# A change to a kernel

A Trainium2 kernel in raw Bass. Each change is traced through the code before it is run; then its result is given, and at the end why.

## The inputs

From the reference program:

~~~python
kernel_name = 'mk_seq_preln_d1_jaxref_r4_9ed6d1'
_drawn_inputs = setup_inputs
def setup_inputs(seed: int=0):
    np.random.seed(seed)
    _w = jnp.asarray
    def _L0_attn_setup():
        import jax, jax.numpy as jnp
        import numpy as np
        DIM = 256
        HEADS = 16
        DIM_HEAD = 64
        DIM_INNER = HEADS * DIM_HEAD
        def rms_norm(x, gamma):
            eps = 1e-12
            norm = jnp.maximum(jnp.linalg.norm(x, axis=-1, keepdims=True), eps)
            return x / norm * x.shape[-1] ** 0.5 * (gamma + 1.0)
        key = jax.random.key(seed)
        k1, k2, k3 = jax.random.split(key, 3)
        x = jax.random.normal(k1, (2, 512, DIM), dtype=jnp.float32)
        gamma = jnp.zeros((DIM,), dtype=jnp.float32)
        w_qkv = jax.random.normal(k2, (DIM, DIM_INNER * 3), dtype=jnp.float32) * DIM ** (-0.5)
        w_out = jax.random.normal(k3, (DIM_INNER, DIM), dtype=jnp.float32) * DIM_INNER ** (-0.5)
        return {'x': x, 'gamma': gamma, 'w_qkv': w_qkv, 'w_out': w_out}
    _L0_attn_in = _L0_attn_setup()
    def _L0_ffn_setup():
        import jax, jax.numpy as jnp
        import numpy as np
        NUM_EXPERTS = 8
        TOP_K = 2
        key = jax.random.key(seed)
        ks = jax.random.split(key, 4)
        B, S, H, F = (4, 1024, 256, 1024)
        x = jax.random.normal(ks[0], (B, S, H), dtype=jnp.float32)
        router_w = jax.random.normal(ks[1], (H, NUM_EXPERTS), dtype=jnp.float32) * 0.02
        w1 = jax.random.normal(ks[2], (H, F), dtype=jnp.float32) * 0.02
        b1 = jnp.zeros((F,), dtype=jnp.float32)
        w2 = jax.random.normal(ks[3], (F, H), dtype=jnp.float32) * 0.02
        b2 = jnp.zeros((H,), dtype=jnp.float32)
        return {'x': x, 'router_w': router_w, 'w1': w1, 'b1': b1, 'w2': w2, 'b2': b2}
    _L0_ffn_in = _L0_ffn_setup()
    _d = {'L0_attn_x': _L0_attn_in['x'], 'L0_attn_gamma': _L0_attn_in['gamma'], 'L0_attn_w_qkv': _L0_attn_in['w_qkv'], 'L0_attn_w_out': _L0_attn_in['w_out'], 'L0_ffn_router_w': _L0_ffn_in['router_w'], 'L0_ffn_w1': _L0_ffn_in['w1'], 'L0_ffn_b1': _L0_ffn_in['b1'], 'L0_ffn_w2': _L0_ffn_in['w2'], 'L0_ffn_b2': _L0_ffn_in['b2']}
    _x0 = _d['L0_attn_x']
    _d['L0_attn_x'] = jax.random.normal(jax.random.fold_in(jax.random.key(seed), 1), (8, 512, 256), dtype=_x0.dtype)
    del _x0
    return _d
def setup_inputs(seed=0):
    import zlib
    import numpy as np
    out = dict(_drawn_inputs(seed))
    spreads = {'L0_attn_gamma': (0.0, 0.416), 'L0_ffn_b1': (0.0, 0.1), 'L0_ffn_b2': (0.0, 0.1)}
    factors = {'L0_ffn_router_w': 8.0}
    for name, (base, spread) in spreads.items():
        noise = np.random.default_rng([zlib.crc32(name.encode()), seed]).standard_normal(out[name].shape)
        drawn = base * np.exp(spread * noise) if base else spread * noise
        out[name] = jnp.asarray(drawn.astype(out[name].dtype))
    for name, factor in factors.items():
        out[name] = (out[name] * factor).astype(out[name].dtype)
    return out
~~~

## The kernel

This version passes the check below. Parts that the changes do not touch are left out, as marked.

~~~python
from contextlib import ExitStack
import concourse.bass as bass
from concourse import mybir
F32 = mybir.dt.float32
F32R = mybir.dt.float32r
ALU = mybir.AluOpType
ACT = mybir.ActivationFunctionType
AX = mybir.AxisListType
P = 128
B, SEQ, D = 8, 512, 256
HEADS, DH = 16, 64
INNER = HEADS * DH
FF = 1024
EXPERTS = 8
TT = SEQ // P
KT = D // P
FT = FF // P
PAIRS = HEADS // 2
NPAIR = B * PAIRS
NHEAD = B * HEADS
NUNIT = 2 * NHEAD
SPB = 2 * HEADS
# ... lines 23 to 28 left out
LAST_LN_SLOT = NUNIT
SPLIT_STEP = 13
FIRST_STEP = -10
LAST_STEP = NUNIT // 2 + 1
STEPS = NUNIT // 2
SPB_STEPS = SPB // 2
FIRST_SLOT = LN_SLOT - SPB
LAST_SLOT = NUNIT + 3
UP_SLOT = NUNIT
TAIL_UPS = 4
QUAD = 32
WARM = {FIRST_STEP: 12, -3: 1}
PS_SCORE = (0, 2)
PS_PT = (4, 6)
PS_FIRST = {("xt", 0): 6, ("xt", 1): 7, ("k", 0): 4, ("q", 0): 6, ("q", 1): 4, ("k", 1): 5, ("v", 0, 0): 4, ("v", 0, 1): 5}
PS_Q_FIRST = 5
PS_UP = (0, 1)
# ... lines 46 to 52 stand in the diff
    return PS_PT[0] + PS_PT[1] - odd_banks(step)
def tile_banks(n):
    return odd_banks((n + 3) // 2) if n % 2 else even_banks((n + 2) // 2)
def value_bank(pair, h):
    step = 2 * pair + 3
    return even_banks(step) if h else odd_banks(step) + 1
def plan_aux():
    plan, index, bank_of = {}, {}, []
    for step in range(FIRST_STEP, LAST_STEP + 1):
        blocks = []
        if step == -4:
            blocks += [(7, "xt", 0), (8, "xt", 1)]
        if step == -3:
            blocks += [(1, "k", 0), (9, "q", 0)]
        if step == 0:
            blocks += [(5, "v", 0, 0), (6, "v", 0, 1)]
        if step % 2 == 0 and step // 2 + 1 in range(1, NPAIR):
            blocks += [(1, "q", step // 2 + 1), (3 if step else 4, "k", step // 2 + 1)]
        if step % 4 == 3 and (step + 1) // 4 in range(1, NPAIR // 2):
            blocks.append((1, "v", (step + 1) // 4, 0))
        if step % 4 == 1 and step // 4 in range(1, NPAIR // 2):
            blocks.append((1, "v", step // 4, 1))
        for quarter in range(NPAIR // 2 - 1):
            since = step - (4 * quarter + 8)
# ... lines 77 to 83 stand in the diff
            bank_of.append(PS_FIRST[tuple(task)] if tuple(task) in PS_FIRST else by_place[place])
            plan.setdefault(step, []).append((index[tuple(task)], place, *task))
    last_out = []
    for tile in range(TT):
        task = ("out", NPAIR // 2 - 1, tile)
        index[task] = len(index)
        bank_of.append(PS_LAST_OUT[tile])
        last_out.append((index[task], 0, *task))
    return plan, index, bank_of, last_out
def layer_kernel(nc, x, gamma_cols, w_qkv, w_out, router_w, w1, b1_cols, w2, b2_rows, ident, out):
    aux_at, aux_index, bank_of, last_out = plan_aux()
    out_tasks = [task for task in aux_index if task[0] == "out"]
    other_tasks = [task for task in aux_index if task[0] != "out"]
    x_v = x.rearrange("b (p t) d -> b p t d", t=TT)
    out_v = out.rearrange("b (p t) d -> b p t d", t=TT)
    blocks_dram = nc.dram_tensor("blocks_scratch", (2 * B - 1, P, TT, D), F32, kind="Internal").ap()
    x1_dram = nc.dram_tensor("x1_scratch", (B, P, TT, D), F32, kind="Internal").ap()
# ... lines 101 to 105 left out
    with ExitStack() as ctx:
# ... lines 107 to 110 left out
        ps = ctx.enter_context(nc.psum_tensor("ps", [P, 8, 512], F32))
# ... lines 112 to 114 left out
        w2s = [w[:, KT * FF:KT * FF + FT * D].rearrange("p (k n) -> p k n", k=FT) for w in wbig]
# ... lines 116 to 118 left out
        b1_sb = sb("b1_sb", [P, FT], F32)
# ... lines 120 to 128 left out
        xres = sb("xres", [P, TT, D], F32)
# ... lines 130 to 150 left out
        f_x1 = [prob[:, 2, :].rearrange("p (t d) -> p t d", t=TT), xres[:, :, :]]
# ... lines 152 to 156 left out
        def hidden(part, f):
            assert (STEPS - 2) % NHALF == 0
# ... lines 159 to 212 left out
        s_prob = sem("probabilities_normalised")
# ... lines 214 to 217 left out
        s_halves = sem("halves_out_copied")
# ... lines 219 to 222 left out
        s_auxfull = sem("aux_block_in_psum")
        s_auxhi = sem("aux_hi_done")
        s_aux = sem("aux_block_done")
        s_added = sem("output_block_added")
        s_x1 = sem("x1_stored")
# ... lines 228 to 236 left out
        s_gelu = sem("gelu_done")
# ... lines 238 to 251 left out
        def added_no(quarter, part):
            return out_tasks.index(("out", quarter, part)) + 1
# ... lines 254 to 276 left out
        POOL_CHUNKS = (0, 1, 2, 3, 4, 5, 6, 7, 8, 9)
        POOL_HI = (1, 2, 3, 4, 5, 6, 7, 8)
# ... lines 279 to 282 left out
        first_stage.append(xres[:, 0:2, :])
# ... lines 284 to 298 left out
        def wait_weight_split(eng, i):
            if i in POOL_CHUNKS:
                eng.wait_ge(s_wlo_pool, POOL_CHUNKS.index(i) + 1)
            else:
                eng.wait_ge(s_wlo, i + 1 - sum(j < i for j in POOL_CHUNKS))
        def load_weight(sp, i):
            if nth_in_stage[i]:
                wait_weight_split(sp, max(j for j in range(i) if stage_of[j] == stage_of[i]))
            elif stage_of[i] == 1:
                sp.wait_ge(s_auxfull, aux_index[("xt", KT - 1)] + 1)
            if loads_of[i] == 1:
                sp.dma_start(weight_stage(i), weight_chunk(i)[0]).then_inc(s_wload[stage_of[i]], 16)
                return
            for k in range(KT):
                sp.dma_start(weight_stage(i)[:, k], weight_chunk(i)[0][:, k]).then_inc(s_wload[stage_of[i]], 16)
        def weight_slots(slot):
            return slot_of_chunks.get(slot, [])
        def ln_task(slot):
            if slot < FIRST_SLOT + SPB // 2:
                return (0, slot - FIRST_SLOT) if 0 <= slot - FIRST_SLOT < 9 else None
            b, rel = divmod(slot, SPB)
# ... lines 320 to 326 stand in the diff
        def early_blocks(step):
            return [block for block in aux_of(step)[0] if block[1:3] != (3, "k")]
        def pair_at(step):
            pair, odd = divmod(step - 3, 2)
            return pair if not odd and 0 <= pair < NPAIR else None
        def halves_of(pair):
            first = 2 * pair % NHALF
            return (slice(0, 3, 2), True) if first == 2 else (slice(first, first + 2), False)
        def pair_tokens(pair, tile):
            tile = (tile + 2) % TT if halves_of(pair)[1] else tile
            return slice(tile * P, (tile + 1) * P)
        def turned_blocks(step):
            return [block for block in aux_of(step)[1] if block[2] == "xt"]
        def late_blocks(step):
            return [block for block in aux_at.get(step, [])
                    if block[1:3] == (3, "k") or block[1] > 3 and block[2] != "xt"]
        def odd_tiles(n):
# ... lines 344 to 355 left out
        def _(sp):
# ... lines 357 to 368 left out
            def regroup(pair):
                if pair >= 1:
                    sp.wait_ge(s_att, pair)
                for h, dst in ((0, (att_hi_v, att_lo_v)), (1, (att_lo_v, att_hi_v))):
                    sp.wait_ge(s_halves, 2 * pair + h + 1)
# ... lines 374 to 376 left out
            def load_input(m):
                source = x_v[m] if m < B else x1_dram[m - B]
# ... lines 379 to 389 left out
            def load_x1(c):
                sp.dma_start(f_x1[c % 2], x1_dram[c]).then_inc(s_fx1[c % 2], 16)
            for slot in range(FIRST_SLOT, LAST_SLOT + 1):
                b, rel = divmod(slot, SPB)
                if slot == UP_SLOT + 1:
                    sp.wait_ge(s_pt, 2 * NUNIT - 2)
                    load_x1(0)
                if rel == 24:
# ... lines 398 to 401 left out
                    if b + 2 >= B:
                        sp.wait_ge(s_x1, 16 * (b + 3 - B))
# ... lines 404 to 409 left out
                if rel % 4 == 3 and 0 <= pair < NPAIR:
                    regroup(pair)
                if rel == 23 and 0 <= b < B:
                    spread_input(b + 1)
                if rel == 13 and 1 <= b < B:
                    sp.wait_ge(s_added, added_no(4 * b - 1, 1))
                    sp.dma_start(x1_dram[b - 1], xres[:, :, :]).then_inc(s_x1, 16)
                if rel == 14 and 0 <= b < B:
                    if b >= 1:
                        sp.wait_ge(s_x1, 16 * b)
                    else:
                        sp.wait_ge(s_first_lo_pool, 2)
                    sp.dma_start(xres[:, :, :], x_v[b]).then_inc(s_xres, 16)
                if rel == 20 and 0 <= b < B:
# ... lines 424 to 426 left out
                        load_weight(sp, i + 1)
            def spread_logits(c):
                sp.wait_ge(s_flt, c + 1)
                if c >= 1:
                    sp.wait_ge(s_frs, c)
                blocks = r_blocks[:, :, 0:2 * EXPERTS].rearrange("p (t g) e -> p g t e", t=TT)
                for g in range(P // QUAD):
                    sp.dma_start(r_parts[g * QUAD:(g + 1) * QUAD], blocks[:, g]).then_inc(s_frt, 16)
            def store_out(c, part):
                pieces = 2 if c == B - 1 and part == 1 else 1
                for i in range(pieces):
                    sp.wait_ge(s_fo, 2 * c + part + 1 + i)
                    tiles = slice(2 * part + i, 2 * part + i + 2 // pieces)
                    sp.dma_start(out_v[c][:, tiles], f_o[:, c % 2, tiles]).then_inc(s_out[c % 2], 16)
            sp.wait_ge(s_pv, STEPS)
            spread_input(B + 1)
            sp.dma_start(b2_sb[:, :], b2_rows).then_inc(s_b2, 16)
# ... lines 444 to 459 stand in the diff
                store_out(c, 1)
                if c + 2 < B:
                    sp.wait_ge(s_base, c + 1)
                    load_x1(c + 2)
            sp.wait_ge(s_out[0], 32 * (B // 2))
            sp.wait_ge(s_out[1], 32 * (B // 2) + 16)
        @block.tensor
        def _(pe):
            def products(dst, stationary, moving, first, last):
                terms = [(0, 0), (1, 0), (0, 1)]
                for n, (i, j) in enumerate(terms):
                    ins = pe.matmul(dst, stationary[i], moving[j], start=first and n == 0,
                                    stop=last and n == len(terms) - 1)
                return ins
            def scores(n):
                pair, tile = divmod(n, TT)
                if n == 0:
                    pe.wait_ge(s_auxhi, aux_index[("k", 0)] + 1)
# ... lines 478 to 484 left out
                if n % 2 == 0:
                    for block in aux_of(n // 2 - 1)[0]:
                        if block[1:3] == (2, "out"):
                            pe.wait_ge(s_added, added_no(*block[3:]))
# ... lines 489 to 495 left out
                        pe.matmul(ps[:, PS_SCORE[n % 2] + h, :], part[rows, q_part, q0:q0 + P], part[rows, k_part, :],
                                  start=q_part == QH, stop=False)
                if n == 0:
                    pe.wait_ge(s_aux, done_no("k", 0))
                for h in range(2):
                    rows = slice(h * DH, (h + 1) * DH)
                    pe.matmul(ps[:, PS_SCORE[n % 2] + h, :], part[rows, QH, q0:q0 + P], part[rows, KL, :],
                              start=False, stop=True).then_inc(s_score, 1)
            def transpose_prob(n):
                bank = tile_banks(n)
                step = (n + 3) // 2 if n % 2 else (n + 2) // 2
                projected = [block[2:] for block in aux_of(step - 1)[0] if block[2] in "qkv"]
                valued = pair_at(step - 1)
                if step % 2:
                    if n % 2 and n >= 3:
                        pe.wait_ge(s_ptlo, 2 * (n - 1) + 2)
                    elif n >= 2:
                        if projected:
# ... lines 514 to 519 stand in the diff
                    elif n % 2 and projected:
                        pe.wait_ge(s_aux, done_no(*projected[-1]))
                    elif n >= 2:
                        pe.wait_ge(s_ptlo, 2 * (n - 2) + 2)
                    if valued is not None:
                        pe.wait_ge(s_halves, 2 * valued + (1 if n % 2 else 2))
                for a in range(2 * TT):
                    if a % TT == 0:
                        pe.wait_ge(s_prob, 2 * n + a // TT + 1)
                    for r in range(2):
                        rows = slice(r * DH, (r + 1) * DH)
                        ins = pe.transpose(ps[:, bank + r, a * DH:(a + 1) * DH],
                                           prob[rows, n % NPROB, a * P:(a + 1) * P], identity[rows, rows])
                        if a == 2 * TT - 1:
                            ins.then_inc(s_pt, 1)
            def weighted_values(pair):
                quad = pair // 2
                pe.wait_ge(s_aux, done_no("v", quad, 1))
                for h in range(2):
                    pe.wait_ge(s_ptlo, 2 * min(TT * pair + TT + h, NUNIT))
                    if pair == NPAIR - 1:
                        pe.wait_ge(s_added, added_no(NPAIR // 2 - 2, 1))
# ... lines 542 to 547 left out
            def first_product(dst, base, queries):
                for i, j in ((0, 0), (1, 0), (0, 1)):
# ... lines 550 to 553 left out
                    for k in range(KT):
                        if j == 0:
                            pe.wait_ge(s_auxhi, aux_index[("xt", k)] + 1)
# ... lines 557 to 568 left out
            def aux(step, block_no, place, kind, *args):
# ... lines 570 to 611 left out
                        pe.wait_ge(s_first_lo_pool, 2)
                    elif quad < PAIRS // 2:
                        wait_weight_split(pe, 2 * quad - 1)
                    for t in range(2):
                        c = (2 * part + t) * P
                        for k in range(KT):
                            ins = products(bank[:, t * D:(t + 1) * D], [v[:, k, c:c + P] for v in xT],
                                           [w[:, k, base:base + 4 * DH] for w in wqkv], k == 0, k == KT - 1)
                elif kind == "out":
                    quarter, part = args
                    wait_weight_split(pe, 6 if quarter < 2 else 7)
                    if part == 0:
                        pe.wait_ge(s_att, 2 * quarter + 2)
                    for i in range(2):
                        for pair in (2 * quarter, 2 * quarter + 1):
                            ins = products(bank[:, i * D:(i + 1) * D],
                                           [a[:, pair % NATT, pair_tokens(pair, 2 * part + i)] for a in attT],
# ... lines 629 to 636 stand in the diff
                        ins = products(ps[:, aux_bank(block_no), 0:D],
                                       [a[:, pair % NATT, pair_tokens(pair, tile)] for a in attT],
                                       [w[:, pair % PAIRS, :] for w in wout], pair % 2 == 0, pair % 2 == 1)
                        if pair == NPAIR - 1:
                            ins.then_inc(s_auxfull, 1)
            def wait_x2_split(c):
                if c == 0:
                    pe.wait_ge(s_xlo, B)
                else:
                    pe.wait_ge(s_fxtlo, c)
            def route(c):
                wait_x2_split(c)
                if c >= 1:
                    pe.wait_ge(s_flt, c)
                else:
                    pe.wait_ge(s_exp, 2 * NUNIT)
                for k in range(KT):
                    for part in range(2):
                        ins = pe.matmul(ps[0:2 * EXPERTS, PS_ROUTER, :], rw_parts[:, k, :],
                                        f_xT[part][c % 2][:, k, :], start=k == 0 and part == 0,
                                        stop=k == KT - 1 and part == 1)
                ins.then_inc(s_frm, 1)
            def up(c, f):
                n = c * FT + f
                if n == 0:
                    wait_x2_split(0)
                    wait_weight_split(pe, 9)
# ... lines 664 to 669 stand in the diff
                ins.then_inc(s_up, 1)
            def down(c, tile):
                part, t = divmod(tile, 2)
                if c >= 1 and t == 0:
                    pe.wait_ge(s_fo, 2 * (c - 1) + part + 1)
                for f in range(FT):
                    if tile == 0:
                        pe.wait_ge(s_hlo, c * FT + f + 1)
                    ins = products(ps[:, down_bank(c, tile), t * D:(t + 1) * D],
                                   [hidden(i, f)[:, tile * P:(tile + 1) * P] for i in range(2)],
                                   [w[:, f, :] for w in w2s], f == 0, f == FT - 1)
                if t == 1 or tile == TT - 2 and c == B - 1:
                    ins.then_inc(s_down, 1)
            def keep_warm(count):
                for n in range(count):
                    pe.matmul(ps[:, PS_SCORE[1], :], pT[0][:, 0, 0, 0:P], pT[0][:, 0, 0:2, :], start=True, stop=True)
            SCORE_TILES = {1: (4,), 2: (5,)}
            pe.wait_ge(s_warm, 1)
            for step in range(FIRST_STEP, LAST_STEP + 1):
                keep_warm(WARM.get(step, 0))
                first, rest = aux_of(step)
                tail = 2 * step - UP_SLOT
                if 0 <= 2 * step - 3 < NUNIT:
                    transpose_prob(2 * step - 3)
                for n in SCORE_TILES.get(step, (2 * step, 2 * step + 1)):
                    if 0 <= n < NUNIT:
# ... lines 696 to 707 stand in the diff
                    weighted_values(pair_at(step))
                for block_of_aux in rest:
                    aux(step, *block_of_aux)
                    if step == 0 and block_of_aux[2] == "k":
                        scores(2)
                        transpose_prob(0)
                    if step == 0 and block_of_aux[2:] == ("v", 0, 0):
                        scores(3)
                if 0 <= tail < TAIL_UPS and step < LAST_STEP:
                    up(0, tail + 1)
            route(0)
# ... lines 719 to 733 stand in the diff
        def _(act):
            def aux_hi(block_no, place, kind, *args):
                if kind == "out":
                    return
                if (kind, *args) == ("q", 0):
                    act.wait_ge(s_q_first_full, 1)
                else:
                    act.wait_ge(s_auxfull, block_no + 1)
                bank = ps[:, aux_bank(block_no), :]
                if kind == "xt":
                    k, = args
                    act.wait_ge(s_gain, 1)
                    ins = act.activation(xT[0][:, k, :], bank, ACT.Copy, scale=gain[:, k:k + 1])
                elif kind == "q":
                    pair, = args
                    if pair >= 2:
                        act.wait_ge(s_score, 2 * TT * (pair - 1))
                    start = P if pair == 0 else 0
                    if start:
                        act.activation(nat[:, 0, QH, 0:start], ps[:, PS_Q_FIRST, 0:start], ACT.Copy, scale=SCALE)\
                            .then_inc(s_q_first_hi, 1)
                        act.wait_ge(s_auxfull, block_no + 1)
# ... lines 756 to 786 left out
                    act.activation(prob[:, n % NPROB, j * SEQ:(j + 1) * SEQ],
                                   ps[:, PS_SCORE[n % 2] + j, :], ACT.Exp,
                                   bias=negmax[:, n % 4, j:j + 1], accum_out=rowsum[:, n % 4, j:j + 1])\
                        .then_inc(s_exp, 1)
            def copy_halves(pair, h):
                act.wait_ge(s_pv, 2 * pair + h + 1)
                if h == 0 and pair >= 1:
                    act.wait_ge(s_merge, 64 * pair)
                act.activation(halves_out[:, h, :], ps[:, value_bank(pair, h), :], ACT.Copy).then_inc(s_halves, 1)
            def gelu(n):
                act.wait_ge(s_up, n + 1)
                if n >= 3:
                    act.wait_ge(s_hlo, n - 2)
                act.activation(f_h[n % 3], ps[:, PS_UP[n % 2], :], ACT.Gelu_apprx_tanh,
                               bias=b1_sb[:, n % FT:n % FT + 1]).then_inc(s_gelu, 1)
            def split_weights(slot):
                for g in {FIRST_SLOT + 2: (0,), -7: (1, 2)}.get(slot, ()):
# ... lines 804 to 813 stand in the diff
                    if step == 1 and block_of_aux[2:] == ("v", 0, 0):
                        transposed_hi(0)
                        exp(2)
                    aux_hi(*block_of_aux)
                if step == 1:
                    exp(3)
                if pair_at(step - 1) is not None:
                    copy_halves(pair_at(step - 1), 1)
                if 0 <= 2 * step - 3 < NUNIT:
                    transposed_hi(2 * step - 3)
                if 0 <= 2 * step - 2 < NUNIT and step != 1:
                    transposed_hi(2 * step - 2)
                split_weights(2 * step)
                if step == LAST_STEP:
                    split_weight(10)
                if 0 <= 2 * step < NUNIT and step != 1:
                    exp(2 * step)
                for block_of_aux in early_blocks(step):
# ... lines 832 to 837 stand in the diff
                    aux_hi(*block_of_aux)
                if 0 <= 2 * step + 1 < NUNIT and step != 1:
                    exp(2 * step + 1)
                if 0 <= 2 * step - UP_SLOT < TAIL_UPS:
                    gelu(2 * step + 1 - UP_SLOT)
                split_weights(2 * step + 1)
            copy_halves(NPAIR - 1, 0)
            copy_halves(NPAIR - 1, 1)
            def router_exp(c):
                act.wait_ge(s_frs, c + 1)
                act.activation(r_exp[:, :, :], r_shift[:, :, :], ACT.Exp).then_inc(s_fre, 1)
            for c in range(B):
                for f in range(TAIL_UPS if c == 0 else 0, FT):
                    gelu(c * FT + f)
                    if c == 0 and f == TT:
                        split_weight(11)
                    if f == (TT - 1 if c else FT - 1) and c + 1 < B:
# ... lines 855 to 860 left out
        def _(pool):
            pool.memset(halves[:, :], -0.5).then_inc(s_half, 1)
            pool.wait_ge(s_half, 1)
            def powers(n, tiles=slice(0, TT)):
                pool.wait_ge(s_var, n + 1)
                pool.tensor_tensor(ln_scale[:, tiles], ln_var[:, tiles], halves[:, tiles], ALU.pow).then_inc(s_pow, 1)
            def times(dst, src, scalar):
                return pool.tensor_scalar(dst, src, scalar, 1.0, ALU.mult, ALU.mult)
            def hidden_hi(n):
                c, f = divmod(n, FT)
                pool.wait_ge(s_gelu, n + 1)
                if c == 0 and f in (0, TT):
                    pool.wait_ge(s_pv, 2 * NPAIR - 2 if f == 0 else 2 * NPAIR)
                if c >= 1 and f == 0:
                    pool.wait_ge(s_down, 2 * c)
                pool.tensor_scalar(hidden(0, f), f_h[n % 3], 1.0, 1.0, ALU.mult, ALU.mult)\
                    .then_inc(s_hhi, 1)
            def split_weight(i):
                hi_part, lo_part = weight_chunk(i)[1]
# ... lines 880 to 886 stand in the diff
            def normalise_prob(n):
                pool.wait_ge(s_inv, n + 1)
                for j in range(2):
                    p = prob[:, n % NPROB, j * SEQ:(j + 1) * SEQ]
                    times(p, p, rowinv[:, n % 4, j:j + 1]).then_inc(s_prob, 1)
            def attention_out(pair):
                pool.wait_ge(s_merge, 64 * (pair + 1))
                pool.tensor_tensor(att_hi_v[:, :], att_hi_v[:, :], att_lo_v[:, :], ALU.add).then_inc(s_head, 1)
                pool.wait_ge(s_head, pair + 1)
                if pair >= NATT:
                    pool.wait_ge(s_auxfull, aux_index[("out", (pair - NATT) // 2, 1)] + 1)
                times(attT[0][:, pair % NATT, :], att_hi_v[:, :], 1.0).then_inc(s_atthi, 1)
                pool.wait_ge(s_atthi, pair + 1)
                pool.tensor_tensor(attT[1][:, pair % NATT, :], att_hi_v[:, :], attT[0][:, pair % NATT, :],
                                   ALU.subtract).then_inc(s_att, 1)
            def input_hi(m):
                pool.wait_ge(s_spread, N_SPREAD * m)
                pool.wait_ge(s_auxfull, aux_index[("v", 4 * m - 1, 1)] + 1)
                for k in range(KT):
                    times(by_group(xT[0])[:, k], xn_turned[:, k], gain[:, k:k + 1] if m < B else 1.0).then_inc(s_xhi, 1)
            for step in range(FIRST_STEP, LAST_STEP + 1):
                if step == -4:
                    pool.wait_ge(s_xn_first, TT)
                    for g in (1, 2):
                        pool.wait_ge(s_first_hi, g + 1)
                        pool.tensor_tensor(first_parts[g][1], first_stage[g], first_parts[g][0], ALU.subtract)\
                            .then_inc(s_first_lo_pool, 1)
                if 0 <= 2 * step - 1 < NUNIT:
                    normalise_prob(2 * step - 1)
                task = ln_task(2 * step - 1)
                if 2 * step - 1 == LAST_LN_SLOT + 1:
                    powers(B + 2)
                elif task == (0, 4):
                    powers(0, slice(0, 2))
# ... lines 921 to 945 stand in the diff
        def _(dve):
            chain = [0]
            def link(ins):
                chain[0] += 1
                ins.then_inc(s_dve, 1)
                dve.wait_ge(s_dve, chain[0])
            dve.memset(pT[0][:, 0, 0:2, :].bitcast(F32), 0.0).then_inc(s_warm, 1)
            def statistics_step(src, t, first, last, variance, op):
                ins = dve.bn_stats(ln_stats[:, t, :], src)
                if t == last:
                    link(ins)
                    for tile in range(first, last + 1):
                        ins = dve.bn_aggr(ln_mv[:, tile, :], ln_stats[:, tile, :])
                    link(ins)
                    tiles = slice(first, last + 1)
                    dve.tensor_scalar(ln_var[:, tiles], ln_mv[:, tiles, 1], variance, None, op).then_inc(s_var, 1)
            def attention_statistics(src, t, first, last):
# ... lines 963 to 972 left out
            def aux_done(block_no, place, kind, *args):
                bank = ps[:, aux_bank(block_no), :]
                if kind == "out":
                    quarter, part = args
                    dve.wait_ge(s_auxfull, block_no + 1)
                    if quarter == NPAIR // 2 - 1:
                        dve.wait_ge(s_added, added_no(quarter - 1, part // 2))
                        dve.tensor_tensor(xres[:, part, :], bank[:, 0:D], xres[:, part, :], ALU.add).then_inc(s_added, 1)
                        return
                    if quarter % 4 == 0:
                        dve.wait_ge(s_xres, 16 * (quarter // 4 + 1))
                    else:
                        dve.wait_ge(s_added, added_no(quarter - 1, part))
                    tiles = slice(2 * part, 2 * part + 2)
                    dve.tensor_tensor(xres[:, tiles, :], bank.rearrange("p (t d) -> p t d", t=2), xres[:, tiles, :],
                                      ALU.add).then_inc(s_added, 1)
                    return
                hi_no = done_no(kind, *args)
                if (kind, *args) == ("q", 0):
                    dve.wait_ge(s_q_first_hi, 1)
                    lo(nat[:, 0, QL, 0:P], ps[:, PS_Q_FIRST, 0:P], nat[:, 0, QH, 0:P], SCALE).then_inc(s_q_first, 1)
                dve.wait_ge(s_auxhi, hi_no)
                if kind == "xt":
                    k, = args
                    ins = lo(xT[1][:, k, :], bank, xT[0][:, k, :], gain[:, k:k + 1])
                elif kind == "q":
                    part = nat[:, args[0] % 2]
                    start = P if args[0] == 0 else 0
                    ins = lo(part[:, QL, start:], bank[:, start:], part[:, QH, start:], SCALE)
                elif kind == "k":
                    part = nat[:, args[0] % 2]
                    ins = lo(part[:, KL, :], bank, part[:, KH, :])
                else:
                    quad, part = args
                    for t in range(2):
                        slots = v_slots(quad, 2 * part + t)
                        ins = lo(slots[:, :, 1:3, :],
                                 bank[:, t * D:(t + 1) * D].rearrange("p (g h d) -> p g h d", g=2, h=2),
                                 slots[:, :, 0::3, :])
                ins.then_inc(s_aux, 1)
# ... lines 1013 to 1053 left out
            def hidden_lo(n):
                dve.wait_ge(s_hhi, n + 1)
                lo(hidden(1, n % FT), f_h[n % 3], hidden(0, n % FT)).then_inc(s_hlo, 1)
# ... lines 1057 to 1108 left out
            for step in range(FIRST_STEP, LAST_STEP + 2):
                if 0 <= 2 * step - 1 < NUNIT and step < STEPS - 1:
                    row_inverse(2 * step - 1)
                if step == 1:
                    row_max(2)
                    aux_done(*late_blocks(0)[0])
                    row_max(3)
                    row_inverse(2)
                    for block_of_aux in late_blocks(0)[1:]:
                        aux_done(*block_of_aux)
                    transposed_lo(0)
                else:
                    for block_of_aux in late_blocks(step - 1):
                        aux_done(*block_of_aux)
                    if 0 <= 2 * step - 1 < NUNIT and step >= STEPS - 1:
# ... lines 1124 to 1136 left out
                for block_of_aux in sorted(early_blocks(step), key=lambda block: block[1:3] != (2, "out")):
                    aux_done(*block_of_aux)
                slot_tasks(2 * step)
                slot_tasks(2 * step + 1)
                for block_of_aux in turned_blocks(step):
                    aux_done(*block_of_aux)
                if split_step(step):
                    input_lo(split_step(step))
# ... lines 1145 to 1187 left out
                    if last:
                        dve.wait_ge(s_down, 2 * c + 3)
                    ins = dve.scalar_tensor_tensor(f_o[:, c % 2, tile, :],
                                                   ps[:, down_bank(c, tile), tile % 2 * D:(tile % 2 + 1) * D],
                                                   r_weight[:, c % 2, tile:tile + 1],
                                                   f_o[:, c % 2, tile, :], ALU.mult, ALU.add)
                    if tile % 2 == 1 or c == B - 1 and part == 1:
                        ins.then_inc(s_fo, 1)
            for c in range(B):
                first = len(HIDDEN_SLOTS) if c == 0 else 0
                for f in range(first, FT):
                    hidden_lo(c * FT + f)
                    if f == first and c == 0:
                        weight_lo(10)
                    if f == TT - 1 and c == 0:
                        turn_logits(0)
                    if f == TT and c == 0:
# ... lines 1205 to 1213 stand in the diff
                    routing_shift(0)
                    routing_weight(0)
                    base(0)
                if c + 2 < B:
                    for t in range(TT):
                        ffn_stats(c + 2, t)
                if c + 1 < B:
                    turn_logits(c + 1)
                if c + 2 < B:
                    ffn_normalise(c + 2)
                    turn_input(0)
                    turn_input(1)
# ... lines 1226 to 1231 stand in the diff
def kernel(**inputs):
    import numpy as np
    import concourse.bacc as bacc
    from concourse.bass_utils import run_bass_kernel_spmd
    get = lambda name: np.asarray(inputs[name])
    arrays = {
        "x": get("L0_attn_x"),
        "gamma_cols": np.ascontiguousarray(get("L0_attn_gamma").reshape(KT, P).T),
        "w_qkv": get("L0_attn_w_qkv"),
        "w_out": get("L0_attn_w_out"),
        "router_w": get("L0_ffn_router_w"),
        "w1": get("L0_ffn_w1"),
        "b1_cols": np.ascontiguousarray(get("L0_ffn_b1").reshape(FT, P).T),
        "w2": get("L0_ffn_w2"),
        "b2_rows": np.ascontiguousarray(np.broadcast_to(get("L0_ffn_b2"), (P, D))),
        "ident": np.eye(P, dtype=np.float32),
    }
    arrays = {f"in_{k}": np.ascontiguousarray(v) for k, v in arrays.items()}
    nc = bacc.Bacc("TRN2", target_bir_lowering=False, num_devices=1)
    args = [nc.dram_tensor(k, v.shape, mybir.dt.from_np(v.dtype), kind="ExternalInput").ap()
# ... lines 1252 to 1256 left out
~~~

## The check

Each version is built for the chip and then run in the instruction-level simulator with its race detector on. The run must end, and the outputs must be finite and agree with the reference within bounds. A version can fail by a data race, a semaphore race, a deadlock, NaN or inf, wrong values, a read of memory that it has not written, or a refusal by the build. The simulator fills memory that was never written with NaN and refuses most reads of bytes that still belong to an earlier tile. The race detector takes semaphore waits and drains, with what follows from them, as order. Queue order serves between TensorE's matmuls and transposes, except in the row-tile case below; on another engine it does not order a compute instruction's write after an earlier compute instruction's read, whatever the distance. It also counts as data races, when nothing orders them, two engines on one PSUM bank and 32-partition quadrant, reads included; two matmuls from different row tiles of one tiling mode into one bank and quadrant; and two Pool instructions in which different Q7 cores both read or both write the same 16 partitions, the cores being counted from each operand's start partition. A wait on an engine's compute instruction covers its earlier compute instructions. Most reads of SBUF or PSUM bytes last written under another tensor's name are refused, padding included.

## Change 1, to the kernel above

~~~diff
--- before.py
+++ after.py
@@ -46,7 +46,7 @@
 PS_ROUTER = 2
 PS_DOWN = (5, 6)
 PS_LAST_DOWN = 3
-PS_LAST_OUT = (7, 6, 5, 4)
+PS_LAST_OUT = (7, 4, 3, 1)
 def odd_banks(step):
     return PS_PT[0] if (step + 1) // 2 % 2 else PS_PT[1]
 def even_banks(step):
@@ -77,7 +77,7 @@
             if quarter == NPAIR // 2 - 2 and since == 0:
                 blocks += [(1, "out", quarter, 0), (3, "out", quarter, 1)]
             elif quarter < NPAIR // 2 - 2 and since in (0, 2):
-                blocks.append((2, "out", quarter, since // 2))
+                blocks.append((2 if step < STEPS - 2 else 1, "out", quarter, since // 2))
         for place, *task in sorted(blocks):
             index[tuple(task)] = len(index)
             by_place = {1: odd_banks(step), 2: PS_SCORE[0], 3: odd_banks(step) + 1}
@@ -320,7 +320,7 @@
             return (b + 1, LN_SLOTS[rel]) if rel in LN_SLOTS and 0 <= b < B else None
         def split_step(step):
             b, rel = divmod(step, SPB_STEPS)
-            return b + 1 if rel == SPLIT_STEP and 0 <= b < B else None
+            return b + 1 if rel == SPLIT_STEP + (b == B - 1) and 0 <= b < B else None
         def aux_of(step):
             blocks = aux_at.get(step, [])
             return [block for block in blocks if block[1] <= 3], [block for block in blocks if block[1] > 3]
@@ -444,16 +444,17 @@
             spread_logits(0)
             wait_weight_split(sp, N_CHUNKS - 1)
             load_input(B + 2)
-            sp.wait_ge(s_added, added_no(NPAIR // 2 - 1, TT - 1))
-            sp.dma_start(x1_dram[B - 1], xres[:, :, :]).then_inc(s_x1, 16)
-            sp.wait_ge(s_x1, 16 * B)
-            load_x1(1)
             for c in range(B):
                 if c + 1 < B:
                     spread_logits(c + 1)
                 if c + 2 < B:
                     store_blocks(B + c + 2)
                     spread_input(B + c + 2)
+                if c == 0:
+                    sp.wait_ge(s_added, added_no(NPAIR // 2 - 1, TT - 1))
+                    sp.dma_start(x1_dram[B - 1], xres[:, :, :]).then_inc(s_x1, 16)
+                    sp.wait_ge(s_x1, 16 * B)
+                    load_x1(1)
                 if c + 3 < B:
                     load_input(B + c + 3)
                 store_out(c, 0)
@@ -514,6 +515,8 @@
                             pe.wait_ge(s_aux, done_no(*projected[-1]))
                         else:
                             pe.wait_ge(s_ptlo, 2 * (n - 3) + 2)
+                        if step == STEPS - 1:
+                            pe.wait_ge(s_added, added_no(NPAIR // 2 - 3, 1))
                 else:
                     if n == 1:
                         pe.wait_ge(s_aux, done_no("v", 0, 1))
@@ -629,8 +632,7 @@
                                            [w[:, pair % PAIRS, :] for w in wout], pair % 2 == 0, pair % 2 == 1)
                 ins.then_inc(s_auxfull, 1)
             def last_outs():
-                pe.wait_ge(s_halves, STEPS)
-                pe.wait_ge(s_added, added_no(NPAIR // 2 - 2, 1))
+                pe.wait_ge(s_gelu, FT)
                 for pair in (NPAIR - 2, NPAIR - 1):
                     pe.wait_ge(s_att, pair + 1)
                     for block_no, _, _, _, tile in last_out:
@@ -664,6 +666,8 @@
                     pe.wait_ge(s_exp, 2 * NUNIT - 2)
                 if n >= 2:
                     pe.wait_ge(s_gelu, n - 1)
+                if n == FT + 1:
+                    pe.wait_ge(s_added, len(out_tasks))
                 for k in range(KT):
                     ins = products(ps[:, PS_UP[n % 2], :], [w[:, k, f * P:(f + 1) * P] for w in w1s],
                                    [v[c % 2][:, k, :] for v in f_xT], k == 0, k == KT - 1)
@@ -696,12 +700,12 @@
                         scores(n)
                 if 0 <= 2 * step - 2 < NUNIT and step != 1:
                     transpose_prob(2 * step - 2)
+                if 0 <= tail < TAIL_UPS:
+                    up(0, tail)
                 for block_of_aux in first:
                     if block_of_aux[1:3] == (2, "out") and first[-1][2] == "k":
                         begin_keys(step, *first[-1])
                     aux(step, *block_of_aux)
-                if 0 <= tail < TAIL_UPS:
-                    up(0, tail)
                 if step == LAST_STEP:
                     up(0, tail + 1)
                 if pair_at(step) is not None:
@@ -719,15 +723,16 @@
             for c in range(B):
                 for f in range(TAIL_UPS if c == 0 else 0, FT):
                     up(c, f)
-                if c == 0:
-                    last_outs()
                 if c + 1 < B:
                     route(c + 1)
                 if c == 0:
                     wait_weight_split(pe, N_CHUNKS - 1)
-                    pe.wait_ge(s_added, len(out_tasks) - 1)
+                    pe.wait_ge(s_added, added_no(NPAIR // 2 - 2, 1))
+                    pe.wait_ge(s_halves, STEPS)
                 down(c, 0)
                 down(c, 1)
+                if c == 0:
+                    last_outs()
                 down(c, 2)
                 down(c, 3)
         @block.scalar
@@ -804,10 +809,12 @@
                     act.wait_ge(s_first_load[g], 16 * KT)
                     act.activation(first_parts[g][0], first_stage[g], ACT.Copy).then_inc(s_first_hi, 1)
                 for i in weight_slots(slot):
-                    if i not in POOL_HI:
+                    if i not in POOL_HI and i != 9:
                         split_weight(i)
             def split_weight(i):
                 wait_weight_loaded(act, i)
+                if i == 9:
+                    act.wait_ge(s_auxfull, aux_index[("k", NPAIR - 1)] + 1)
                 act.activation(weight_chunk(i)[1][0], weight_stage(i), ACT.Copy).then_inc(s_whi, 1)
             for step in range(FIRST_STEP, LAST_STEP + 1):
                 for block_of_aux in late_blocks(step - 1):
@@ -832,6 +839,8 @@
                     aux_hi(*block_of_aux)
                 if 0 <= 2 * step - UP_SLOT < TAIL_UPS:
                     gelu(2 * step - UP_SLOT)
+                if step == STEPS - 2:
+                    split_weight(9)
                 if pair_at(step) is not None and step < LAST_STEP:
                     copy_halves(pair_at(step), 0)
                 for block_of_aux in turned_blocks(step):
@@ -880,7 +889,7 @@
                 if i in POOL_HI:
                     wait_weight_loaded(pool, i)
                     if i == 8:
-                        pool.wait_ge(s_auxfull, aux_index[("k", NPAIR - 1)] + 1)
+                        pool.wait_ge(s_auxfull, aux_index[("q", NPAIR - 1)] + 1)
                     times(hi_part, weight_stage(i), 1.0).then_inc(s_whi, 1)
                 pool.wait_ge(s_whi, i + 1)
                 pool.tensor_tensor(lo_part, weight_stage(i), hi_part, ALU.subtract).then_inc(s_wlo_pool, 1)
@@ -921,25 +930,29 @@
                     powers(1, slice(2, TT))
                 elif task and task[0] and task[1] == 3:
                     powers(task[0] + 1)
-                if split_step(step):
+                if split_step(step) and split_step(step) < B:
                     input_hi(split_step(step))
+                if step == STEPS - 4:
+                    split_weight(8)
                 if step == STEPS - 1:
                     split_weight(9)
                 if 0 <= 2 * step < NUNIT:
                     normalise_prob(2 * step)
+                if split_step(step) == B:
+                    input_hi(B)
                 if pair_at(step - 1) is not None:
                     attention_out(pair_at(step - 1))
                 for slot in (2 * step, 2 * step + 1):
                     for i in weight_slots(slot):
-                        if i in POOL_CHUNKS and i != 9:
+                        if i in POOL_CHUNKS and i < 8:
                             split_weight(i)
                     if slot in HIDDEN_SLOTS:
                         hidden_hi(HIDDEN_SLOTS.index(slot))
             for c in range(B):
                 for f in range(len(HIDDEN_SLOTS) if c == 0 else 0, FT):
-                    if c == 0 and f == FT - 2:
-                        attention_out(NPAIR - 1)
                     hidden_hi(c * FT + f)
+                if c == 0:
+                    attention_out(NPAIR - 1)
                 if c + 2 < B:
                     powers(B + c + 3)
         @block.vector
@@ -1205,9 +1218,6 @@
                         weight_lo(11)
                     if f == (TT - 1 if c else FT - 3) and c + 1 < B:
                         ffn_split(c + 1)
-                    if f == FT - 3 and c == 0:
-                        for block_of_out in last_out:
-                            aux_done(*block_of_out)
                 if c >= 1:
                     base(c)
                 if c == 0:
@@ -1226,6 +1236,9 @@
                 if c + 1 < B:
                     routing_shift(c + 1)
                 finish(c, 0)
+                if c == 0:
+                    for block_of_out in last_out:
+                        aux_done(*block_of_out)
                 if c + 1 < B:
                     routing_weight(c + 1)
                 finish(c, 1)
~~~

### Trace

1. The hunks in order.
- `PS_LAST_OUT` goes from (7,6,5,4) to (7,4,3,1).
- `plan_aux` gives out blocks place 1 from step STEPS-2 on.
- `split_step` is one step later for b == B-1.
- SP stores `x1_dram[B-1]` and loads x1(1) inside c == 0.
- `transpose_prob` gains an `s_added` wait at step STEPS-1.
- `last_outs` waits on `s_gelu` in place of `s_halves` and `s_added`.
- `up` waits on `s_added` at n == 9.
- `up(0, tail)` moves before the first aux blocks.
- `last_outs` moves between down(0,1) and down(0,2), with new waits before down(0,0).
- ACT splits chunk 9 at step STEPS-2 behind k(63).
- Pool chunk 8 waits for q(63) and runs at STEPS-4.
- Pool's `input_hi(B)` follows `normalise_prob(2*step)`, and `attention_out(63)` follows hidden_hi(7).
- DVE adds the last outs after `finish(0, 0)`.

2. Constants: NPAIR = 64, NUNIT = 256, STEPS = 128, LAST_STEP = 129, SPB_STEPS = 16, FT = 8. Quarters 0..30 are planned. Quarter 29 falls at steps 124 and 126, and quarter 30 at step 128. Only out(29,1) changes place: from 2 (bank 0) to 1, where odd_banks(126) = 127//2 = 63, odd, so bank 4.

3. Who else uses bank 4? Step 126 transposes 249 into 4,5 and 250 into 6,7, then issues out(29,1). The wait for tile 249's readers is inside `aux`, whose lines are left out. Place 1 already served q blocks and out(30,0) under the same bank relation, so it has to handle a freshly transposed bank. Next, step 127 transposes 251 into 6,7 and 252 into 4,5. The new line `pe.wait_ge(s_added, added_no(NPAIR // 2 - 3, 1))` names (29,1) and precedes the transposes of 252. That is the needed read-before-overwrite order.

4. Could that wait hang? out(29,1) is added by DVE in step 126 through `early_blocks(126)`, after PE's step 126. In `scores(254)` the old wait vanishes since `block[1:3] == (2, "out")` no longer matches. Bank 0 no longer holds the block, so nothing is lost. The test `block[2] in "qkv"` is false for "out", so `projected` stays empty and `s_ptlo` 500 is awaited for tile 252. No cycle.

5. `split_step`: step 126 gives b = 7, rel = 14, so 8. Step 125 gives None. `input_hi(8)` waits for v(31,1), issued at step 125, and for the spread of slot 247. It now follows normalise_prob(252), which needs `s_inv` 253. DVE's `input_lo(8)` is last in step 126. Would DVE wait on Pool before giving inverse 252? The printed step-1 branch does `row_inverse(2)` before the slot tasks, so unit 2*step is inverted in its own step. The general lines are left out, but that pattern puts it ahead.

6. up(0,0) before out(30,*) at step 128: it needs `s_xlo` 8 (DVE step 126), chunk 9 (Pool step 127) and `s_exp` 510. Each lies before PE's outs in dependence. Bank 0 is score bank of unit 254, read by exp before 510. up(0,2) at step 129 needs gelu(0), ACT step 128; up(0,3) needs gelu(1), which needs up(0,1) of step 128. All are issued earlier.

7. `s_whi` is raised by two engines. Pool's chunk 8 waits for `s_whi` ≥ 9; could ACT's chunk 9 supply that count? Pool issues chunk 8 at step 124, before normalise_prob(250) of step 125. ACT's step 126 runs transposed_hi(250) before split_weight(9), and tile 250's transposes wait on `s_prob` from that normalisation. A wait on an engine's compute instruction covers its earlier compute instructions, so chunk 8's increment comes first. Pool's chunk 9 waits for 10, and chunk 10 follows 9 on ACT.

8. Destinations of chunks 8 and 9. `w2s` starts at column KT*FF = 2048 of `wbig`, so w1 occupies 0..2047. The weight layout lines are left out. up(0,0) waits for chunk 9 even for f = 0, which fits a split by k: chunk 8 over the q columns of k = 0, chunk 9 over its k columns. The waits on q(63) and k(63) match that. v(31,1) at step 125 would read other columns. When SP issues load 9 is not visible either; Pool's split of 8 happens no later than its old k(63) condition allowed.

9. Banks of the last outs. Bank 7 held out(30,1): PE waits for `added_no(30, 1)` before down(0,0). Bank 4 held tile 255's transposes: weighted_values(63) waits `s_ptlo` 512. Bank 3 was score unit 255, h = 1; route(0) waited `s_exp` 512. Bank 1 was up(0,7): `pe.wait_ge(s_gelu, FT)` covers gelu(7). Router uses 2 and the downs use 5, 6; value_bank(63) gives 5 and 6, covered by `s_halves` 128. Each tile has its own bank, so interleaving pair 62 and 63 clears no neighbour's has_written bits.

10. Next users: up(1,1), n = 9, writes bank 1 after `s_added` ≥ len(out_tasks). Bank 3 is written again only as the last down of c = 7. Bank 7 and 4 have no later printed user.

11. Cycle around c = 0. PE: route(1), down(0,0), down(0,1), last_outs, down(0,2), down(0,3). down needs `s_hlo` 8, which DVE gives in its f loop, no longer held by last outs. last_outs need `s_att` 64, given by Pool after hidden_hi(7), which needs gelu(7) and regroup(63) of the SP loop. DVE: finish(0,0) needs down(0,1), then the four adds, then finish(0,1). No wait points backwards.

12. SP: spread_logits(1), needed by DVE's routing_shift(1) before finish(0,0), is issued before the `s_added` wait. Left where it was, that store would have blocked it. store_blocks(10) and spread_input(10) need ffn_normalise(2), also earlier on DVE. load_x1(1) writes `xres` only after `s_x1` 16*B; base(1) is in c = 1. x1_dram[7] is read by load_input(15) at c = 4. load_input(10) precedes the loop.

13. Lifetime of `attT` and `wout`: they may now be read after base(0) and ffn_stats(2). Whether `f_o` or another FFN buffer aliases `attT` is in left-out lines. The printed aliases (`f_x1` on prob and xres, w2s on wbig) do not touch them. Pool's attention_out(63) writes its own attT slot behind out((63-NATT)//2, 1).

14. Weighing: the riskiest new access is the last out tile in bank 1, a bank of `up`. It is closed before by `pe.wait_ge(s_gelu, FT)` and after by the n == FT + 1 wait. Remaining doubt sits in the unseen load schedule of chunk 9 and unseen aliases. No printed line yields a fault, so the forecast is a pass.

Verdict before the run: it passes the check (chance of passing: 77 in 100).

### Result

The version passed the check. It also gave the right result on a Trainium2 chip.

## Why change 1 passed

A near version failed with a data race:

~~~text
PsumBankConflict: PSUM bank conflict (core 0): PE WRITE(ps) and the earlier DVE READ(ps) both use PSUM bank 4, partitions 0-31, and nothing orders them: the earlier instruction is DVE instruction #1355 and engine PE is only synchronized with DVE instructions through #1354.
Prior Instruction I-20051 : DVE TensorTensor wait:S[output_block_added]>=58 out=[dt.float32@xres_set+512:[[1024, 128], [1, 512]]] in=[dt.float32@ps_set+2048:[[4096, 128], [1, 512]], dt.float32@xres_set+512:[[1024, 128], [1, 512]]] op=AluOpType.add  update:S[output_block_added]++1
[cut]
~~~

From that version to this one:

~~~diff
--- before.py
+++ after.py
@@ -516,4 +516,6 @@
                         else:
                             pe.wait_ge(s_ptlo, 2 * (n - 3) + 2)
+                        if step == STEPS - 1:
+                            pe.wait_ge(s_added, added_no(NPAIR // 2 - 3, 1))
                 else:
                     if n == 1:
~~~

The easiest place to break is the new bank of `out(29,1)`. The changed `plan_aux` line gives it place 1 at step 126, so `odd_banks(126)` puts it in bank 4 instead of bank 0. At step 127 `tile_banks(252)` is also 4, so PE transposes tile 252 over a bank that DVE may still be adding into `xres`. Bank 0 had its guard in `scores`, on blocks whose `block[1:3] == (2, "out")`; a place 1 block no longer matches it. The `s_ptlo` wait for tile 252, at 500, reaches only to the readers of tile 249.

The near version lacks `pe.wait_ge(s_added, added_no(NPAIR // 2 - 3, 1))`. Its message names a DVE add that waits for 58, which is `added_no(28, 1)`. The add reads `ps` from element 2048, bank 4, and writes `xres` from element 512, the tiles of part 1. That is `out(29,1)`. PE was synchronised through #1354, one instruction short of #1355; #1354 is likely the last DVE instruction that PE's earlier waits cover, among them the `s_ptlo` wait at 502 for tile 251.

The deciding rule is in the message and on the PSUM page: two engines on one bank and quadrant need an order, reads included. The added wait for 60 supplies it.

The trace in hindsight. The forecast was right. Steps 2 and 3 decided it: step 2 placed `out(29,1)` in bank 4, and step 3 placed tile 252 there too and named the new `s_added` wait as the order between them. Step 4 noted correctly that the `scores` wait drops out. Steps 3, 5, 8, 10 and 13 leaned on left-out lines: the wait inside `aux`, the general inverse order, the chunk layout and load schedule, `down_bank`, and the aliases of `attT`. The pass settles these for the simulator's checks, and the chip run gave the right result. Step 14 ranked bank 1 as the riskiest access; the near run failed on bank 4 instead.

To carry over. When a block moves to another PSUM bank, list the next writer of the new bank and the wait that orders it after the block's reader, and check whether guards that select by the old placement still match.
